# A change to a kernel

A Trainium2 kernel in raw Bass. Each change is traced through the code before it is run; then its result is given, and at the end why.

## The inputs

From the reference program:

~~~python
kernel_name = 'mk_decoder_preln_d1_seqx_r8_6ef2df'
~~~

The reference program's inputs, by name, type and shape:

~~~text
x: float32 [8, 256, 128]
ctx_1024: float32 [8, 1601, 128]
mask_Bx1x1xS2_ff0: float32 [8, 1, 1, 1601]
L0_attn_Wq: float32 [128, 128]
L0_attn_Wk: float32 [128, 128]
L0_attn_Wv: float32 [128, 128]
L0_attn_Wo: float32 [128, 128]
L0_attn_rel_emb: float32 [32, 16]
L0_xattn_cq_w: float32 [128, 128]
L0_xattn_cq_b: float32 [128]
L0_xattn_ck_w: float32 [128, 128]
L0_xattn_ck_b: float32 [128]
L0_xattn_cv_w: float32 [128, 128]
L0_xattn_cv_b: float32 [128]
L0_xattn_co_w: float32 [128, 128]
L0_xattn_co_b: float32 [128]
L0_xattn_co_g: float32 [128]
L0_xattn_co_be: float32 [128]
L0_xattn_sq_w: float32 [128, 128]
L0_xattn_sq_b: float32 [128]
L0_xattn_sk_w: float32 [128, 128]
L0_xattn_sk_b: float32 [128]
L0_xattn_sv_w: float32 [128, 128]
L0_xattn_sv_b: float32 [128]
L0_xattn_so_w: float32 [128, 128]
L0_xattn_so_b: float32 [128]
L0_xattn_so_g: float32 [128]
L0_xattn_so_be: float32 [128]
L0_xattn_fi_w: float32 [128, 512]
L0_xattn_fi_b: float32 [512]
L0_xattn_fo_w: float32 [512, 128]
L0_xattn_fo_b: float32 [128]
L0_xattn_fo_g: float32 [128]
L0_xattn_fo_be: float32 [128]
L0_ffn_w_gate: float32 [128, 8]
L0_ffn_w_gate_up: float32 [8, 128, 1024]
L0_ffn_w_down: float32 [8, 512, 128]
~~~

## The kernel

This version passes the check below. Parts that the changes do not touch are left out, as marked.

~~~python
import numpy as np
import concourse.bass as bass
from concourse import mybir
from contextlib import ExitStack
F32 = mybir.dt.float32
F32R = mybir.dt.float32r
BF16 = mybir.dt.bfloat16
U32 = mybir.dt.uint32
I32 = mybir.dt.int32
ALU = mybir.AluOpType
ACT = mybir.ActivationFunctionType
AX = mybir.AxisListType
B, S, D = 8, 256, 128
H, HD = 16, 8
NCTX = 1601
TOK = B * S
NT = TOK // 128
QT = S // 128
PAIRS = H // 2
TERMS_Q = (0, 0, 0, 1, 1, 2)
TERMS_K = (0, 1, 2, 0, 1, 0)
# ... lines 22 to 27 stand in the diff
FT = FF // 128
E = 8
RAWS = 4
SLOT_TILES = (2 * TOK + E * 127) // 128
EPS = 1e-5
NBUCKET = 32
NREL = 2 * S - 1
BW = S + 128
CTX_TILES = (NCTX + 127) // 128
LAST_BATCH = B - 1
MASK_COLS, MASK_REST = divmod(B * NCTX, 128)
# ... lines 39 to 43 left out
def head_selector():
    sel = np.zeros((128, 2, 2, 32), np.float32)
    for c in range(4):
        for parity in range(2):
            row = 2 * HD * parity + HD * (c % 2)
# ... lines 49 to 52 left out
class Build:
# ... lines 54 to 61 left out
    def sem(self, name, stack):
        self.names += 1
        if not self.sems:
            stack.callback(self.clear)
        self.sems.append(self.nc.alloc_semaphore(f"{name}_{self.names}"))
        return self.sems[-1]
# ... lines 68 to 71 left out
def allocate(k):
    nc = k.nc
    k.X = k.sb("X", [128, NT, D])
# ... lines 75 to 91 left out
    k.HALF = k.sb("HALF", [128, NT])
    k.BANK = [k.stack.enter_context(nc.psum_tensor(f"bank{i}", [128, 512], F32)) for i in range(8)]
# ... lines 94 to 98 left out
    k.dQ = [dram(f"q_parts{i}", [3, 2, HD, PAIRS, TOK], BF16) for i in range(3)]
    k.dK = [dram(f"k_parts{i}", [3, 2, HD, PAIRS, TOK], BF16) for i in range(3)]
    k.dC = dram("ctx_k_parts", [B, 3, 2, HD, PAIRS, NCTX], BF16)
    k.dX = dram("expert_tokens", [TOK, D], F32)
    k.dYS = dram("expert_rows", [2 * TOK + 128 * SLOT_TILES, D], F32)
    k.dMask = dram("mask_parts", [3, B * NCTX], BF16)
# ... lines 105 to 110 left out
def zeros(k, shape, ones=False):
    return bass.AP(tensor=k.ins["fills"].tensor, offset=int(ones) * (TOK // 2),
                   ap=[[0, n] for n in shape] + [[1, TOK // 2]])
def phase_setup(k):
    nc, I = k.nc, k.ins
    with ExitStack() as st:
# ... lines 117 to 125 left out
        mask = k.sb("mask", [128, MASK_COLS + MASK_REST], stack=st)
# ... lines 127 to 142 left out
                  bass.AP(tensor=I["mask"].tensor, offset=0, ap=[[MASK_COLS, 128], [1, MASK_COLS]])),
                 (mask[0:1, MASK_COLS:],
                  bass.AP(tensor=I["mask"].tensor, offset=128 * MASK_COLS, ap=[[MASK_REST, 1], [1, MASK_REST]])),
# ... lines 146 to 148 left out
        def _(sp):
            sp.wait_ge(mask_cleared, 1)
            for dst, src in loads:
                sp.dma_start(dst, src).then_inc(loaded, 16)
# ... lines 153 to 156 left out
            sp.dma_start(k.QP[ROW_MASK:ROW_MASK + 3, :, :, :].rearrange("r p s n -> r (p s) n").bitcast(F32),
                         zeros(k, [3, 2 * PAIRS], ones=True)).then_inc(stored, 16)
            sp.dma_start(k.KP[ROW_M:ROW_M + 3, :, :].bitcast(F32), zeros(k, [3, PAIRS], ones=True)).then_inc(stored, 16)
# ... lines 160 to 166 left out
        def _(pl):
            nc.gpsimd.memset(k.KP[96:128, :, :].bitcast(F32), 0.0).then_inc(cleared_pool, 1)
            pl.wait_ge(cleared_pool, 1)
            nc.gpsimd.memset(k.QP[:, 6:, :, :].bitcast(F32), 0.0).then_inc(cleared_pool, 1)
        @block.vector
        def _(v):
            nc.vector.memset(mask[:, MASK_COLS:], 0.0).then_inc(mask_cleared, 1)
            nc.vector.memset(k.HALF[:, :], -0.5)
            nc.vector.memset(k.QP[:, 0:6, :, :].bitcast(F32), 0.0).then_inc(cleared_v, 1)
# ... lines 176 to 195 left out
            for i in range(4):
                src = k.RING[2][:, 128 * i:128 * (i + 1)]
# ... lines 198 to 206 left out
        def _(pe):
# ... lines 208 to 217 left out
def phase_norm(k, src, dst, then_transpose=True):
    nc = k.nc
    with ExitStack() as st:
# ... lines 221 to 226 left out
        NG = NT // 4
        block = st.enter_context(nc.Block())
        @block.vector
        def _(v):
            def statistics(g):
                for t in range(4 * g, 4 * g + 4):
                    nc.vector.bn_stats(k.STAT[:, t, :], src[:, t, :]).then_inc(stats, 1)
# ... lines 234 to 251 left out
        def _(pl):
            for g in range(NG):
                four = slice(4 * g, 4 * g + 4)
                pl.wait_ge(eps_added, g + 1)
                nc.gpsimd.tensor_tensor(k.RSTD[:, four], k.RSTD[:, four], k.HALF[:, four], ALU.pow).then_inc(rstd, 1)
        @block.tensor
        def _(pe):
# ... lines 259 to 264 left out
        def _(act):
# ... lines 266 to 268 left out
def split_parts(eng, ns, sem, base, parts, x):
    ns.tensor_copy(parts[0], x).then_inc(sem, 1)
    eng.wait_ge(sem, base + 1)
    split_lower(eng, ns, sem, base + 1, parts, x)
def split_lower(eng, ns, sem, base, parts, x):
    ns.tensor_tensor(x, x, parts[0], ALU.subtract).then_inc(sem, 1)
    eng.wait_ge(sem, base + 1)
    ns.tensor_copy(parts[1], x).then_inc(sem, 1)
    eng.wait_ge(sem, base + 2)
    ns.tensor_tensor(parts[2], x, parts[1], ALU.subtract).then_inc(sem, 1)
def load_queries(k, sp, n, c, sem):
    dQ, tokens = k.dQ[n].ap().rearrange("a s d p n -> (a s d) p n"), slice(512 * c, 512 * (c + 1))
    for t, part in enumerate(TERMS_Q):
# ... lines 282 to 287 stand in the diff
        sp.dma_start(k.KP[r:r + TROWS * parts, :, tokens], dK[0:TROWS * parts, :, tokens]).then_inc(sem, 16)
def phase_projections(k, name, bq, bk, bv):
    nc = k.nc
    wq, n = WQ[name], {"A": 0, "S": 2}[name]
    items = [(what, c) for c in range(4) for what in "qk"]
    owner = [int(i in (2, 5)) for i in range(len(items))]
    turn = [owner[:i + 1].count(owner[i]) for i in range(len(items))]
    with ExitStack() as st:
        xf = k.sb("xf", [128, 4, 512], stack=st)
        parts = k.sb("parts", [128, 2, 3, TOK], BF16, stack=st)
# ... lines 298 to 305 left out
        def _(pe):
            for i, (what, c) in enumerate(items):
# ... lines 308 to 318 left out
        def _(act):
# ... lines 320 to 343 left out
        def _(v):
# ... lines 345 to 353 left out
        def _(pl):
# ... lines 355 to 357 left out
        def _(sp):
            made = 0
            if name == "S":
                sp.dma_start(k.QP[ROW_M:ROW_M + 3, :, :, :].rearrange("r p s n -> r (p s) n").bitcast(F32),
                         zeros(k, [3, 2 * PAIRS])).then_inc(stored, 16)
                made += 1
                sp.dma_start(k.KP[ROW_MASK:ROW_MASK + 3, :, :].bitcast(F32), zeros(k, [3, PAIRS])).then_inc(stored, 16)
# ... lines 365 to 376 left out
            sp.wait_ge(first_in, 16 * (len(K_RUNS) + 2 * len(TERMS_Q)))
NTILES = CTX_TILES
def batch_of(g):
    return divmod(g, PAIRS)
# ... lines 381 to 401 left out
def root(k, pl, g, eps_added, rstd):
    four = slice(4 * g, 4 * g + 4)
    pl.wait_ge(eps_added, g + 1)
    k.nc.gpsimd.tensor_tensor(k.RSTD[:, four], k.RSTD[:, four], k.HALF[:, four], ALU.pow).then_inc(rstd, 1)
def phase_self(k, name):
# ... lines 407 to 410 left out
    GRAIN, PM, SCORE = [k.BANK[0], k.BANK[1], k.PX], k.BANK[2], k.BANK[3:6]
# ... lines 412 to 426 left out
    turns = []
# ... lines 428 to 431 left out
    with ExitStack() as st:
# ... lines 433 to 437 left out
            y = k.sb("PT", [128, 4, 2 * S], stack=st)
# ... lines 439 to 441 left out
        PT = [xt[:, i, :] for i in range(4)] + [y[:, i, :] for i in range(4)]
        OT = more + [own[:, :]]
        MG = k.sb("MG", [128, 3, 2, 2, QT], stack=st)
        MN = k.sb("MN", [128, 3, 2, 2, QT], stack=st)
        MP = k.sb("MP", [128, 3, 8, 3], BF16, stack=st)
# ... lines 447 to 450 left out
        def sem(n):
            return k.sem(n, st)
        grain_made, grain_read, neg_ready, max_split = (sem(n) for n in
                                                        ("grain_made", "grain_read", "neg_ready", "max_split"))
        m_turned, m_rows, s_ready, exp_done = sem("m_turned"), sem("m_rows"), sem("s_ready"), sem("exp_done")
        pv_done, o_read, sums_turned = sem("pv_done"), sem("o_read"), sem("sums_turned")
        rec_done, sums_done = sem("rec_done"), sem("sums_done")
        qk_in = [sem(f"qk_in{c}") for c in range(4)]
        psum_cleared, zero_made = sem("psum_cleared"), sem("zero_made")
        bias_in = [sem(f"bias_in{p}") for p in range(PAIRS)] if bias else None
# ... lines 461 to 463 left out
        def copy_maxima(copy, eng, u):
            b, p = batch_of(2 * u)
            eng.wait_ge(m_turned, u + 1)
            copy(k.QP[ROW_M:ROW_M + 3, p:p + 2, :, b * S:(b + 1) * S],
                 PM[:, :].bitcast(BF16)[ROW_M:ROW_M + 3, :].rearrange("r (j s n) -> r j s n", j=2, s=2)
                 ).then_inc(m_rows, 1)
        @block.tensor
        def _(pe):
            def take_bank(what, n):
                if turn[what, n] >= 3:
                    old, m = turns[turn[what, n] - 3]
                    if old == "g":
                        pe.wait_ge(grain_read, m + 1)
                    else:
                        pe.wait_ge(sums_done, m + 1)
                return grain_bank(what, n)
            def grain(u, i):
                n = 4 * u + i
                b, p = batch_of(2 * u + i // 2)
                bank = take_bank("g", n)
                if b > 0 and b % 2 == 0 and p == 0 and i == 0:
                    pe.wait_ge(qk_in[b // 2], QK_LOADS)
                for qt in range(QT):
                    last = nc.tensor.matmul(bank[:, S * qt:S * (qt + 1)],
                                            k.QP[:, p, i % 2, b * S + 128 * qt:b * S + 128 * (qt + 1)],
                                            k.KP[:, p, b * S:(b + 1) * S], start=True, stop=True)
                last.then_inc(grain_made, 1)
            def scores(u, i):
                n, t = 4 * u + i, i % 2
                b, p = batch_of(2 * u + i // 2)
                if bias and b == 0 and t == 0:
                    pe.wait_ge(bias_in[p], 32)
                if i == 0:
                    pe.wait_ge(m_rows, u + 1)
                if n >= 3:
                    pe.wait_ge(exp_done, n - 2)
                bank = SCORE[n % 3]
                a = b * S + 128 * t
                last = nc.tensor.matmul(bank[:, :], k.KP[:, p, a:a + 128], k.QP[:, p, :, b * S:(b + 1) * S],
                                        start=True, stop=not bias)
                for part in range(2 if bias else 0):
                    last = nc.tensor.matmul(bank[:, :], k.FLIP[:, :],
                                            k.U[:, part, 2 * p:2 * p + 2, 128 - 128 * t:128 - 128 * t + S].bitcast(F32R),
                                            start=False, stop=(part == 1))
                last.then_inc(s_ready, 1)
            def values(u, i):
# ... lines 510 to 524 left out
            def max_rows(u, i):
                pe.wait_ge(max_split, 4 * (u + 1))
                if u > 0:
                    pe.wait_ge(m_rows, u)
# ... lines 529 to 533 left out
            def batch_sums(b, i):
                pe.wait_ge(o_read, PER_BATCH * (b + 1))
                head_sums(k, take_bank("c", b), ot, b).then_inc(sums_turned, 1)
            run(pe_plan, {"s": scores, "g": grain, "m": max_rows, "v": values, "c": batch_sums})
        @block.scalar
        def _(act):
            def exponentials(u, i):
                n = 4 * u + i
                act.wait_ge(s_ready, n + 1)
                if u >= 2:
                    act.wait_ge(pv_done, u - 1)
                nc.scalar.activation(PT[n % 8], SCORE[n % 3][:, :], ACT.Exp).then_inc(exp_done, 1)
            def read_sums(u, i):
# ... lines 547 to 549 left out
                nc.scalar.copy(OT[u % NO], k.PO[:, :]).then_inc(o_read, 1)
# ... lines 551 to 555 left out
        def _(v):
            nc.vector.memset(k.PO[:, :], 0.0).then_inc(psum_cleared, 1)
            def maxima(u, i):
                n, j, s = 4 * u + i, i // 2, i % 2
                p = (2 * u + j) % PAIRS
                if bias and u < PER_BATCH and s == 0:
                    v.wait_ge(bias_in[p], 32)
                if i == 0 and u >= 3:
                    if bias:
                        v.wait_ge(neg_ready, u - 2)
                    else:
                        v.wait_ge(max_split, 4 * (u - 2))
                if bias and n >= 2:
                    v.wait_ge(grain_read, n - 1)
                v.wait_ge(grain_made, n + 1)
                bank = grain_bank("g", n)
                if bias:
                    nc.vector.memset(TOUCH[0:1, n % 2:n % 2 + 1], 0.0)
                    for q in range(QT):
                        last = nc.vector.tensor_tensor_reduce(
                            out=JUNK[:, 2 * (n % 2) + q, :], in0=bank[:, S * q:S * (q + 1)],
                            in1=k.U[:, 0, 2 * p + s, 128 * q:128 * q + S][:, ::-1], scale=1.0, scalar=-3.0e38,
                            op0=ALU.add, op1=ALU.max, accum_out=MG[:, u % 3, j, s, q:q + 1])
                    last.then_inc(grain_read, 1)
                else:
                    nc.vector.tensor_reduce(MN[:, u % 3, j, s, :], bank[:, :].rearrange("p (q n) -> p q n", q=QT),
                                            AX.X, ALU.max, negate=True).then_inc(grain_read, 1)
# ... lines 583 to 588 left out
            def divide(b, i):
                bank = grain_bank("c", b)
# ... lines 591 to 593 left out
                nc.vector.reciprocal(REC, bank[:, S:2 * S]).then_inc(rec_done, 1)
# ... lines 595 to 604 left out
        def _(pl):
            nc.gpsimd.memset(ZERO[:, :], 0.0).then_inc(zero_made, 1)
            pl.wait_ge(zero_made, 1)
            def copy(out, x):
                return nc.gpsimd.tensor_tensor(out, x, ZERO[:, :].broadcast_to(list(x.shape)), ALU.add)
            def split_maxima(u, i):
# ... lines 611 to 617 left out
                parts = [MP[:, u % 3, :, a] for a in range(3)]
                copy(parts[0], x).then_inc(max_split, 1)
                pl.wait_ge(max_split, 4 * u + 1)
                nc.gpsimd.tensor_tensor(x, x, parts[0], ALU.subtract).then_inc(max_split, 1)
                pl.wait_ge(max_split, 4 * u + 2)
                copy(parts[1], x).then_inc(max_split, 1)
                pl.wait_ge(max_split, 4 * u + 3)
                nc.gpsimd.tensor_tensor(parts[2], x, parts[1], ALU.subtract).then_inc(max_split, 1)
            run(pool_plan, {"split": split_maxima})
        @block.sync
        def _(sp):
            if bias:
                for h in range(H):
                    src = bass.AP(tensor=k.dU.ap().tensor, offset=h * NREL, ap=[[1, 128], [H * NREL, 2], [1, BW]])
                    sp.dma_start(k.U[:, :, h, :], src).then_inc(bias_in[h // 2], 16)
            for c in range(1, 4):
                load_keys(k, sp, which, c, qk_in[c])
                load_queries(k, sp, which, c, qk_in[c])
V_BURSTS = (range(0, 4), range(4, 8), range(8, NTILES))
def cross_plan(p):
    T, G, LEAD = NTILES, 16, 3
    what, i = ("T", "T", "K", "K", "V", "V", None, None)[p], 2 * (p % 2)
    rounds = [(what, i, 0), (what, i + 1, 0)] if what else []
    bursts = {tiles[-1]: i for i, tiles in enumerate(V_BURSTS)}
# ... lines 642 to 648 stand in the diff
            if bursts[j] == 0 and p == 0:
                plan.append(("c", 0, 0))
# ... lines 651 to 663 stand in the diff
    return plan
def cross_steps(actions, plan=cross_plan):
    for step in range(-2, B * PAIRS + 1):
        b, p = divmod(step, PAIRS)
        for what, i, ahead in plan(p):
            if what not in actions:
                continue
            if what in ("T", "K", "V"):
                if 0 <= b < LAST_BATCH:
                    actions[what](b + 1, i)
            elif what == "c":
                if b > 0:
# ... lines 676 to 684 stand in the diff
    T, N, G = NTILES, NCTX, 16
# ... lines 686 to 692 stand in the diff
    GRAIN, RING = k.BANK[0:4], [k.BANK[4], k.BANK[5], k.PX]
    NG = len(GRAIN)
    TURNS = cross_ring()
    turn = {x: n for n, x in enumerate(TURNS)}
# ... lines 697 to 704 stand in the diff
        xt = k.XT[:, :].rearrange("p (r n) -> p r n", r=4)
        PT = [own[:, i, :] for i in range(NP - 2)] + [xt[:, 2, :], xt[:, 3, :]]
        KF = xt[:, 0:2, :]
        OT = k.sb("OT", [128, NO, S], stack=st)
        MG = k.sb("MG", [128, 4, 4, 4], stack=st)
        MN = k.sb("MN", [128, 4, 4], stack=st)
        MP = k.sb("MP", [128, 4, 4, 3], BF16, stack=st)
        REC = k.sb("REC", [128, S], stack=st)
        ZERO = k.sb("ZERO", [128, 1], stack=st)
        CN = k.sb("CN", [128, T, D], stack=st)
        CT = k.sb("CT", [128, T * 128], stack=st)
        KPARTS = k.sb("KPARTS", [128, 3, N], BF16, stack=st)
# ... lines 717 to 719 left out
        def sem(n):
            return k.sem(n, st)
        m_ready, m_read = sem("m_ready"), sem("m_read")
        neg_ready, max_split, m_turned, m_rows = sem("neg_ready"), sem("max_split"), sem("m_turned"), sem("m_rows")
        s_ready, exp_done, pv_done = sem("s_ready"), sem("exp_done"), sem("pv_done")
        o_read, sums_turned, rec_done, sums_done = sem("o_read"), sem("sums_turned"), sem("rec_done"), sem("sums_done")
        qk_in = [sem(f"qk_in{c}") for c in range(4)]
        vp_set, zero_made, psum_cleared = sem("vp_set"), sem("zero_made"), sem("psum_cleared")
        ctx_in, ctx_turned, ctx_t_taken = sem("ctx_in"), sem("ctx_turned"), sem("ctx_t_taken")
        k_made, k_taken, k_split, k_stored = sem("k_made"), sem("k_taken"), sem("k_split"), sem("k_stored")
# ... lines 730 to 736 stand in the diff
        kp_in = [sem(f"kp_in{p}") for p in range(PAIRS)]
        block = st.enter_context(nc.Block())
        @block.tensor
        def _(pe):
            def take_bank(what, unit, i):
                n = turn[what, unit, i]
                if n >= 3:
                    old, a, j = TURNS[n - 3]
                    if old == "s":
                        pe.wait_ge(exp_done, T * a + j + 1)
                    elif old == "m":
                        pe.wait_ge(m_rows, a + 1)
                    elif old == "c":
                        pe.wait_ge(sums_done, a + 1)
                    elif old == "T":
                        pe.wait_ge(ctx_t_taken, 4 * a + j + 1)
                    elif old == "K":
                        pe.wait_ge(k_taken, 4 * a + j + 1)
# ... lines 755 to 782 stand in the diff
                if i == 0:
                    if g > 0:
                        pe.wait_ge(o_read, g)
                    if p == 0:
# ... lines 787 to 805 stand in the diff
                pe.wait_ge(o_read, PAIRS * (b + 1))
                head_sums(k, take_bank("c", b, i), lambda g: OT[:, g % NO, :], b).then_inc(sums_turned, 1)
            def turn_context(b, i):
                if i == 0:
                    pe.wait_ge(ctx_in, 32 * (b + 1))
                bank = take_bank("T", b, i)
                for j, t in enumerate(fours[i]):
                    m = rows[t]
                    last = nc.tensor.transpose(bank[:, 128 * j:128 * j + m], CN[0:m, t, :], k.ID[0:m, 0:m])
                last.then_inc(ctx_turned, 1)
            def make_keys(b, i):
                if i == 0:
                    pe.wait_ge(ctx_t_taken, 4 * (b + 1))
                bank = take_bank("K", b, i)
                a, w = chunks[i]
                nc.tensor.matmul(bank[:, 0:w], k.WQK[:, WQ["C"] + 1, :], CT[:, a:a + w],
                                 start=True, stop=True).then_inc(k_made, 1)
            def make_values(b, i):
                bank = take_bank("V", b, i)
                for j, t in enumerate(fours[i]):
                    m = rows[t]
# ... lines 827 to 861 left out
            make_queries(1)
            make_keys(0, 3)
            for g in range(2, 4):
                turn_normed(g)
# ... lines 866 to 872 stand in the diff
            def exponentials(g, t):
                n = T * g + t
                act.wait_ge(s_ready, n + 1)
                if n >= NP:
                    old, tile = divmod(n - NP, T)
                    act.wait_ge(pv_done, NV * old + burst_of[tile] + 1)
                nc.scalar.activation(PT[n % NP][0:rows[t], :], bank_of("s", g, t)[0:rows[t], :],
                                     ACT.Exp).then_inc(exp_done, 1)
# ... lines 881 to 889 stand in the diff
                    act.wait_ge(sums_turned, (g - NO) // PAIRS + 1)
                nc.scalar.copy(OT[:, g % NO, :], k.PO[:, 0:S]).then_inc(o_read, 1)
            def take_turned(b, i):
                act.wait_ge(ctx_turned, 4 * b + i + 1)
                w = min(512, N - 512 * i)
                nc.scalar.copy(CT[:, 512 * i:512 * i + w], bank_of("T", b, i)[:, 0:w]).then_inc(ctx_t_taken, 1)
            def take_keys(b, i):
# ... lines 897 to 899 left out
                a, w = chunks[i]
                nc.scalar.activation(KF[:, i % 2, 0:w], bank_of("K", b, i)[:, 0:w], ACT.Identity,
                                     bias=k.COLS[:, COL["ck"]:COL["ck"] + 1]).then_inc(k_taken, 1)
            def take_first_keys(i):
# ... lines 904 to 906 left out
                a, w = chunks[i]
                for out in (KF0[:, i % 2, 0:w], KPARTS[:, 0, a:a + w]):
                    last = nc.scalar.activation(out, bank_of("K", 0, i)[:, 0:w], ACT.Identity,
                                                bias=k.COLS[:, COL["ck"]:COL["ck"] + 1])
                last.then_inc(k_taken, 1)
            def take_normed(g):
                act.wait_ge(y_turned, g + 1)
                nc.scalar.copy(k.XT[:, 512 * g:512 * (g + 1)], GRAIN[g][:, :]).then_inc(x_taken, 1)
            def take_queries(g):
                act.wait_ge(q_made, g + 1)
                for out in (QF[:, g, :], QPARTS[:, 0, 512 * g:512 * (g + 1)]):
                    last = nc.scalar.activation(out, GRAIN[g][:, :], ACT.Identity, scale=SCALE,
                                                bias=k.COLS[:, 8 + COL["cq"]:9 + COL["cq"]])
                last.then_inc(q_taken, 1)
            for i in range(4):
                take_turned(0, i)
# ... lines 923 to 929 left out
            take_first_keys(3)
            for g in range(2, 4):
                take_normed(g)
                take_queries(g)
# ... lines 934 to 951 stand in the diff
                    v.wait_ge(max_split, 4 * (g - 3))
                nc.vector.tensor_reduce(MN[:, g % 4, :], MG[:, g % 4, :, :], AX.X, ALU.max,
                                        negate=True).then_inc(neg_ready, 1)
            def divide(b, i):
                bank = bank_of("c", b, i)
                v.wait_ge(sums_turned, b + 1)
                nc.vector.reciprocal(REC[:, :], bank[:, S:2 * S]).then_inc(rec_done, 1)
                v.wait_ge(rec_done, b + 1)
                nc.vector.tensor_tensor(k.CAT[:, b * S:(b + 1) * S], bank[:, 0:S], REC[:, :],
                                        ALU.mult).then_inc(sums_done, 1)
            def take_values(b, i):
                bank = bank_of("V", b, i)
                v.wait_ge(v_made, 4 * b + i + 1)
                if i == 0 and b >= 2:
                    v.wait_ge(pv_done, NV * PAIRS * (b - 1))
                for j, t in enumerate(fours[i]):
                    m = rows[t]
                    last = nc.vector.tensor_tensor(VP[b % 2][0:m, t, :, 0:HD],
                                                   bank[0:m, 128 * j:128 * (j + 1)].rearrange("p (h d) -> p h d", h=H),
# ... lines 971 to 1002 left out
            v.wait_ge(late_in, 48)
# ... lines 1004 to 1007 left out
        def _(pl):
            nc.gpsimd.memset(ZERO[:, :], 0.0).then_inc(zero_made, 1)
            pl.wait_ge(zero_made, 1)
            def copy(out, x):
                return nc.gpsimd.tensor_tensor(out, x, ZERO[:, :].broadcast_to(list(x.shape)), ALU.add)
            def split_maxima(g, i):
# ... lines 1014 to 1016 left out
                x, parts = MN[:, g % 4, :], [MP[:, g % 4, :, a] for a in range(3)]
                copy(parts[0], x).then_inc(max_split, 1)
                pl.wait_ge(max_split, 4 * g + 1)
                nc.gpsimd.tensor_tensor(x, x, parts[0], ALU.subtract).then_inc(max_split, 1)
                pl.wait_ge(max_split, 4 * g + 2)
                copy(parts[1], x).then_inc(max_split, 1)
                pl.wait_ge(max_split, 4 * g + 3)
                nc.gpsimd.tensor_tensor(parts[2], x, parts[1], ALU.subtract).then_inc(max_split, 1)
            def split_keys(b, i):
# ... lines 1026 to 1030 left out
                x, parts = KF[:, i % 2, 0:w], [KPARTS[:, j, a:a + w] for j in range(3)]
                copy(parts[0], x).then_inc(k_split, 1)
                pl.wait_ge(k_split, done + 1)
                nc.gpsimd.tensor_tensor(x, x, parts[0], ALU.subtract).then_inc(k_split, 1)
                pl.wait_ge(k_split, done + 2)
                copy(parts[1], x).then_inc(k_split, 1)
                pl.wait_ge(k_split, done + 3)
                nc.gpsimd.tensor_tensor(parts[2], x, parts[1], ALU.subtract).then_inc(k_split, 1)
            def split_first_keys(i):
                a, w = chunks[i]
# ... lines 1041 to 1050 left out
            root(k, pl, 2, eps_added, rstd)
            nc.gpsimd.memset(VP[1][:, :, :, :], 1.0).then_inc(vp_set, 1)
            split_first_keys(2)
            root(k, pl, 3, eps_added, rstd)
            split_first_keys(3)
# ... lines 1056 to 1061 stand in the diff
            dC = k.dC.ap().rearrange("b a s d p n -> (b a s d) p n")
            full = NCTX // 128
            per_batch = 3 * TROWS
            def load_context(b):
                sp.dma_start(CN[:, 0:full, :], ctx[bass.ds(b * NCTX, full * 128), :]
                             .rearrange("(t p) d -> p t d", p=128)).then_inc(ctx_in, 16)
                sp.dma_start(CN[0:rows[full], full, :],
                             ctx[bass.ds(b * NCTX + full * 128, rows[full]), :]).then_inc(ctx_in, 16)
            def store_parts(b):
                if b == 0:
                    sp.wait_ge(k_first, 6)
                    sp.wait_ge(k_rest, 6)
                else:
                    sp.wait_ge(k_split, 16 * b)
                for a in range(3):
                    sp.dma_start(dC[bass.ds(b * per_batch + TROWS * a, TROWS), :, :].rearrange("r p n -> (r p) n"),
# ... lines 1078 to 1094 stand in the diff
            sp.wait_ge(q_split[0], 3)
            store_queries(0)
# ... lines 1097 to 1103 stand in the diff
            sp.wait_ge(q_split[0], 6)
            store_queries(1)
            for c in range(2, 4):
                sp.wait_ge(q_split[1], 3 * (c - 1))
                store_queries(c)
            for p in range(3, PAIRS):
# ... lines 1110 to 1116 stand in the diff
                    load_context(b + 2)
                store_parts(b + 1)
                for p in range(PAIRS):
                    sp.wait_ge(s_ready, T * (PAIRS * b + p + 1))
                    load_keys(b + 1, p)
def phase_output(k, o_weight, o_bias, residual, gain, beta, ffn=False, late=False):
    nc = k.nc
    with ExitStack() as st:
# ... lines 1125 to 1130 left out
        NG = NT // 4
        first_in = k.sem("first_in", st)
        block = st.enter_context(nc.Block())
        if ffn:
            @block.sync
            def _(sp):
# ... lines 1137 to 1141 left out
        if late:
            @block.sync
            def _(sp):
# ... lines 1145 to 1150 left out
        def _(pe):
# ... lines 1152 to 1186 left out
        def _(act):
# ... lines 1188 to 1200 left out
        def _(v):
            def join(g):
# ... lines 1203 to 1205 left out
                if gain is None:
                    nc.vector.tensor_tensor(k.X[:, four, :], ps, residual[:, four, :], ALU.add).then_inc(added, 1)
# ... lines 1208 to 1235 left out
            if ffn:
                v.wait_ge(done, NG)
                nc.vector.tensor_tensor(k.X[:, :, :], k.X[:, :, :], k.Y[:, :, :], ALU.add)
        @block.gpsimd
        def _(pl):
# ... lines 1241 to 1247 left out
            for g in range(NG):
                four = slice(4 * g, 4 * g + 4)
                pl.wait_ge(eps_added, g + 1)
                nc.gpsimd.tensor_tensor(k.RSTD[:, four], k.RSTD[:, four], k.HALF[:, four], ALU.pow).then_inc(rstd, 1)
# ... lines 1252 to 1265 left out
def phase_experts(k):
    nc = k.nc
    with ExitStack() as st:
# ... lines 1269 to 1322 left out
        G_BANK, U_BANK, Y_BANK = k.RING[0:2], k.RING[2:4], k.RING[6:8]
# ... lines 1324 to 1339 left out
        def _(sp):
# ... lines 1341 to 1346 left out
            rows = k.dYS.ap()[0:2 * TOK, :].rearrange("(t p c) d -> p t c d", p=128, c=2)
            for c in range(4):
                sp.dma_start(YF[:, 4 * c:4 * c + 4, :, :], rows[:, 4 * c:4 * c + 4, :, :]).then_inc(y_in[c], 16)
            out = k.out.rearrange("b (q p) d -> p (b q) d", p=128)
            for c in range(4):
                sp.wait_ge(added, c + 1)
                sp.dma_start(out[:, 4 * c:4 * c + 4, :], k.X[:, 4 * c:4 * c + 4, :]).then_inc(out_done, 16)
            sp.wait_ge(out_done, 64)
        @block.tensor
        def _(pe):
# ... lines 1357 to 1400 left out
            def down_products(j, e):
# ... lines 1402 to 1404 left out
                bank = Y_BANK[j % 2]
# ... lines 1406 to 1428 left out
        def _(act):
# ... lines 1430 to 1438 left out
            for c in range(2):
                half = slice(NT * c, NT * (c + 1))
# ... lines 1441 to 1470 left out
        def _(v):
# ... lines 1472 to 1476 left out
            V = nc.vector
# ... lines 1478 to 1586 left out
        def _(pl):
# ... lines 1588 to 1631 left out
            k.KP = k.sb("KP", [128, PAIRS, TOK], BF16, stack=st)
            k.QP = k.sb("QP", [128, PAIRS, 2, TOK], BF16, stack=st)
# ... lines 1634 to 1684 left out
~~~

## The check

Each version is built for the chip and then run in the instruction-level simulator with its race detector on. The run must end, and the outputs must be finite and agree with the reference within bounds. A version can fail by a data race, a semaphore race, a deadlock, NaN or inf, wrong values, a read of memory that it has not written, or a refusal by the build. The simulator fills memory that was never written with NaN and refuses most reads of bytes that still belong to an earlier tile.

## Change 1, to the kernel above

~~~diff
--- before.py
+++ after.py
@@ -22,6 +22,10 @@
 TROWS = 2 * HD
 ROW_M, ROW_MASK = TROWS * len(TERMS_Q), TROWS * len(TERMS_Q) + 3
 K_RUNS = ((0, 3), (3 * TROWS, 2), (5 * TROWS, 1))
+HALF, USED = 64, 54
+HALF_M, HALF_MASK = 32, 35
+HALF_Q = ((0, 0, 3), (24, 2, 1), (38, 1, 2))
+HALF_K = ((0, 0, 3), (24, 0, 1), (38, 0, 2))
 ONES = float(np.array([0x3F803F80], np.uint32).view(np.float32)[0])
 SCALE = float(HD) ** -0.5
 FF = 512
@@ -282,6 +286,13 @@
         for s in range(2):
             r, src = TROWS * t + HD * s, TROWS * part + HD * s
             sp.dma_start(k.QP[r:r + HD, :, s, tokens], dQ[src:src + HD, :, tokens]).then_inc(sem, 16)
+def load_half_queries(k, sp, n, c, sem):
+    for s in range(2):
+        for row, part, count in HALF_Q:
+            r = HALF * s + row
+            src = bass.AP(tensor=k.dQ[n].ap().tensor, offset=(2 * part + s) * HD * PAIRS * TOK + 512 * c,
+                          ap=[[0, count], [PAIRS * TOK, HD], [TOK, PAIRS], [1, 512]])
+            sp.dma_start(k.QP[r:r + HD * count, :, 0, 512 * c:512 * (c + 1)], src).then_inc(sem, 16)
 def load_keys(k, sp, n, c, sem):
     dK, tokens = k.dK[n].ap().rearrange("a s d p n -> (a s d) p n"), slice(512 * c, 512 * (c + 1))
     for r, parts in K_RUNS:
@@ -642,7 +653,10 @@
     plan = []
     for j in range(T):
         t = j + LEAD
-        plan.append(("s", t % T, t // T))
+        if t % T % 2 == 0:
+            plan.append(("s", t % T, t // T))
+        if t % T == T - 2:
+            plan.append(("h", T - 1, t // T))
         if j in (2, 5) and rounds:
             plan.append(rounds[j // 4])
         if j in bursts:
@@ -651,13 +665,13 @@
             if bursts[j] == 1:
                 plan.append(("m", 0, 1))
             plan.append(("v", bursts[j], 0))
-        plan += [("g", g, 2) for g in range(G * j // T, G * (j + 1) // T)]
+        plan += [("g", 2 * g, 2) for g in range(G // 2 * j // T, G // 2 * (j + 1) // T)]
     return plan + [("o", 0, 0), ("neg", 0, 2), ("split", 0, 2)]
 def vector_plan(p):
     plan = []
     for item in cross_plan(p):
         if item[0] in ("V", "c"):
-            at = [i for i, x in enumerate(plan) if x[0] == "g"][-2:]
+            at = [i for i, x in enumerate(plan) if x[0] == "g"][-1:]
             plan.insert(at[0] if at else len(plan), item)
         else:
             plan.append(item)
@@ -676,9 +690,12 @@
                     actions[what](b - 1, i)
             elif 0 <= step + ahead < B * PAIRS:
                 actions[what](step + ahead, i)
+def pieces_of(i):
+    return (i, i + 1) if i < NTILES - 1 else (i,)
 def cross_ring():
     turns = [(what, 0, i) for what in "TKV" for i in range(4)]
-    cross_steps({what: lambda unit, i, what=what: turns.append((what, unit, i)) for what in "smcTKV"})
+    cross_steps({what: lambda unit, i, what=what: turns.append((what, unit, i)) for what in "mcTKV"} |
+                {"s": lambda unit, i: turns.extend(("s", unit, n) for n in pieces_of(i))})
     return turns
 def phase_cross(k):
     nc = k.nc
@@ -686,7 +703,7 @@
     rows = [min(128, N - 128 * t) for t in range(T)]
     CW = (NCTX + 3) // 4
     chunks = [(c * CW, min(CW, N - c * CW)) for c in range(4)]
-    grains = [(s, qt, a, w) for s in range(2) for qt in range(QT) for a, w in chunks]
+    grains = [(s, qt, u, a, w) for qt in range(QT) for u, (a, w) in enumerate(chunks) for s in range(2)]
     NV = len(V_BURSTS)
     burst_of = {t: i for i, tiles in enumerate(V_BURSTS) for t in tiles}
     NP, NO = 8, 10
@@ -697,8 +714,8 @@
     def bank_of(what, unit, i):
         return RING[turn[what, unit, i] % 3]
     fours = [list(range(t, min(t + 4, T))) for t in range(0, T, 4)]
-    LOADS = 16 * (len(K_RUNS) + 1)
-    Q_LOADS = 16 * 2 * len(TERMS_Q)
+    LOADS = 16 * 2 * (len(HALF_K) + 1)
+    Q_LOADS = 16 * 2 * len(HALF_Q)
     with ExitStack() as st:
         VP = [k.sb(f"VP{i}", [128, T, H, HD + 1], stack=st) for i in range(2)]
         own = k.sb("PT", [128, NP - 2, 2 * S], stack=st)
@@ -730,7 +747,7 @@
         v_made, v_taken = sem("v_made"), sem("v_taken")
         k_first, q_made, q_taken, q_stored = sem("k_first"), sem("q_made"), sem("q_taken"), sem("q_stored")
         q_split = [sem("q_split_first"), sem("q_split_rest")]
-        maxima_zero, late_in = sem("maxima_zero"), sem("late_in")
+        rows_set, late_in, first_half = sem("rows_set"), sem("late_in"), sem("first_half")
         k_rest, projected, added, stats, meanvar = (sem(n) for n in ("k_rest", "projected", "added", "stats", "meanvar"))
         eps_added, rstd, normed, y_turned, x_taken = (sem(n) for n in
                                                       ("eps_added", "rstd", "normed", "y_turned", "x_taken"))
@@ -755,28 +772,45 @@
                     else:
                         pe.wait_ge(v_taken, 4 * a + j + 1)
                 return RING[n % 3]
-            def grain(g, u):
-                n = G * g + u
+            def grain(g, first):
+                n = G * g + first
                 b, p = batch_of(g)
-                s, qt, a, w = grains[u]
                 if n >= NG:
-                    pe.wait_ge(m_read, n - NG + 1)
+                    pe.wait_ge(m_read, n - NG + 2)
                 if n == 0:
-                    pe.wait_ge(maxima_zero, 16)
+                    pe.wait_ge(rows_set, 80)
                     pe.wait_ge(q_taken, 4)
-                if p == 0 and u == 0 and b % 2 == 0:
+                if p == 0 and first == 0 and b % 2 == 0:
                     pe.wait_ge(qk_in[b // 2], Q_LOADS)
-                if u == 0:
+                if first == 0:
                     pe.wait_ge(kp_in[p], LOADS * (b + 1))
-                nc.tensor.matmul(GRAIN[n % NG][:, 0:w], k.QP[:, p, s, b * S + 128 * qt:b * S + 128 * (qt + 1)],
-                                 k.KP[:, p, a:a + w], start=True, stop=True).then_inc(m_ready, 1)
-            def scores(g, t):
+                for u in (first, first + 1):
+                    s, qt, _, a, w = grains[u]
+                    half = slice(HALF * s, HALF * s + USED)
+                    nc.tensor.matmul(GRAIN[(G * g + u) % NG][:, 0:w],
+                                     k.QP[half, p, 0, b * S + 128 * qt:b * S + 128 * (qt + 1)],
+                                     k.KP[half, p, a:a + w], start=True, stop=True).then_inc(m_ready, 1)
+            def scores(g, i):
                 b, p = batch_of(g)
-                if t == 0:
+                if i == 0:
                     pe.wait_ge(m_rows, g + 1)
-                bank = take_bank("s", g, t)
-                nc.tensor.matmul(bank[0:rows[t], :], k.KP[:, p, 128 * t:128 * t + rows[t]],
-                                 k.QP[:, p, :, b * S:(b + 1) * S], start=True, stop=True).then_inc(s_ready, 1)
+                if i == T - 1:
+                    pe.wait_ge(first_half, g + 1)
+                    tile_product(g, i, 1, bank_of("s", g, i), 1).then_inc(s_ready, 1)
+                    return
+                banks = [take_bank("s", g, n) for n in pieces_of(i)]
+                for j in range(2):
+                    for s in range(2):
+                        last = tile_product(g, i + j, s, banks[s], j)
+                        if j == 1:
+                            last.then_inc(s_ready, 1)
+            def tile_product(g, t, s, bank, at):
+                b, p = batch_of(g)
+                half = slice(HALF * s, HALF * s + USED)
+                return nc.tensor.matmul(bank[0:rows[t], S * at:S * (at + 1)], k.KP[half, p, 128 * t:128 * t + rows[t]],
+                                        k.QP[half, p, 0, b * S:(b + 1) * S], start=True, stop=True)
+            def last_tile(g, i):
+                tile_product(g, i, 0, take_bank("s", g, i), 0).then_inc(first_half, 1)
             def values(g, i):
                 b, p = batch_of(g)
                 pe.wait_ge(exp_done, T * g + V_BURSTS[i][-1] + 1)
@@ -787,19 +821,21 @@
                         pe.wait_ge(v_taken, 4 * (b + 1))
                 for t in V_BURSTS[i]:
                     for s in range(2):
+                        n, at = (t - t % 2 + s, t % 2) if t < T - 1 else (t, s)
                         spans = [(t % 2, 0, S)] if t < T - 1 else [(0, 0, S // 2), (1, S // 2, S // 2)]
                         for half, q, w in spans:
                             c = 2 * half + s
                             last = nc.tensor.matmul(k.PO[32 * c:32 * c + HD + 1, q:q + w],
                                                     VP[b % 2][0:rows[t], t, 2 * p + s, :],
-                                                    PT[(T * g + t) % NP][0:rows[t], S * s + q:S * s + q + w],
+                                                    PT[(T * g + n) % NP][0:rows[t], S * at + q:S * at + q + w],
                                                     start=(t < 2), stop=(t >= T - 3), skip_group_check=True)
                 last.then_inc(pv_done, 1)
             def max_rows(g, i):
                 pe.wait_ge(max_split, 4 * (g + 1))
                 out = take_bank("m", g, i)[:, :].bitcast(BF16)
                 for j in range(4):
-                    last = nc.tensor.transpose(out[ROW_M:ROW_M + 3, 128 * j:128 * (j + 1)], MP[:, g % 4, j, :],
+                    r = HALF * (j // 2) + HALF_M
+                    last = nc.tensor.transpose(out[r:r + 3, 128 * (j % 2):128 * (j % 2 + 1)], MP[:, g % 4, j, :],
                                                k.IDB[:, :])
                 last.then_inc(m_turned, 1)
             def batch_sums(b, i):
@@ -866,7 +902,7 @@
                 make_queries(g)
             for i in range(4):
                 make_values(0, i)
-            cross_steps({"s": scores, "g": grain, "v": values, "m": max_rows, "c": batch_sums,
+            cross_steps({"s": scores, "h": last_tile, "g": grain, "v": values, "m": max_rows, "c": batch_sums,
                          "T": turn_context, "K": make_keys, "V": make_values})
         @block.scalar
         def _(act):
@@ -881,9 +917,11 @@
             def place_maxima(g, i):
                 b, p = batch_of(g)
                 act.wait_ge(m_turned, g + 1)
-                nc.scalar.copy(k.QP[ROW_M:ROW_M + 3, p, :, b * S:(b + 1) * S],
-                               bank_of("m", g, i)[:, :].bitcast(BF16)[ROW_M:ROW_M + 3, 0:2 * S]
-                               .rearrange("r (s n) -> r s n", s=2)).then_inc(m_rows, 1)
+                for s in range(2):
+                    half_m = slice(HALF * s + HALF_M, HALF * s + HALF_M + 3)
+                    last = nc.scalar.copy(k.QP[half_m, p, 0, b * S:(b + 1) * S],
+                                          bank_of("m", g, i)[:, :].bitcast(BF16)[half_m, 0:S])
+                last.then_inc(m_rows, 1)
             def read_sums(g, i):
                 act.wait_ge(pv_done, NV * (g + 1))
                 if g >= NO:
@@ -934,18 +972,22 @@
             act.wait_ge(q_stored, 16 * 4)
             act.wait_ge(k_first, 6)
             act.wait_ge(k_rest, 6)
-            cross_steps({"s": exponentials, "m": place_maxima, "o": read_sums, "T": take_turned, "K": take_keys})
+            def piece_exponentials(g, i):
+                for n in pieces_of(i):
+                    exponentials(g, n)
+            cross_steps({"s": piece_exponentials, "m": place_maxima, "o": read_sums, "T": take_turned, "K": take_keys})
         @block.vector
         def _(v):
             nc.vector.memset(k.PO[:, :], 0.0).then_inc(psum_cleared, 1)
-            def maxima(g, u):
-                n = G * g + u
-                s, qt, a, w = grains[u]
-                if u == 0 and g >= 4:
+            def maxima(g, first):
+                if first == 0 and g >= 4:
                     v.wait_ge(neg_ready, g - 3)
-                v.wait_ge(m_ready, n + 1)
-                nc.vector.tensor_reduce(MG[:, g % 4, 2 * s + qt, u % 4:u % 4 + 1], GRAIN[n % NG][:, 0:w],
-                                        AX.X, ALU.max).then_inc(m_read, 1)
+                for u in (first, first + 1):
+                    n = G * g + u
+                    s, qt, chunk, a, w = grains[u]
+                    v.wait_ge(m_ready, n + 1)
+                    nc.vector.tensor_reduce(MG[:, g % 4, 2 * s + qt, chunk:chunk + 1], GRAIN[n % NG][:, 0:w],
+                                            AX.X, ALU.max).then_inc(m_read, 1)
             def negate(g, i):
                 v.wait_ge(m_read, G * (g + 1))
                 if g >= 4:
@@ -1056,6 +1098,9 @@
             split_queries(2)
             split_queries(3)
             cross_steps({"split": split_maxima, "K": split_keys})
+            for g in range(B * PAIRS - PAIRS, B * PAIRS):
+                pl.wait_ge(s_ready, T * (g + 1))
+                nc.gpsimd.memset(k.QP[:, g % PAIRS, 0, :], 0.0)
         @block.sync
         def _(sp):
             ctx = k.ins["ctx"].rearrange("b n d -> (b n) d")
@@ -1078,17 +1123,25 @@
                                  KPARTS[:, a, :]).then_inc(k_stored, 16)
                 sp.wait_ge(k_stored, 48 * (b + 1))
             def load_keys(b, p):
-                for r, parts in K_RUNS:
-                    sp.dma_start(k.KP[r:r + TROWS * parts, p, 0:N],
-                                 dC[bass.ds(b * per_batch, TROWS * parts), p, :]).then_inc(kp_in[p], 16)
-                sp.dma_start(k.KP[ROW_MASK:ROW_MASK + 3, p, 0:N],
-                             k.dMask.ap()[:, bass.ds(b * NCTX, NCTX)]).then_inc(kp_in[p], 16)
+                for s in range(2):
+                    for row, part, count in HALF_K:
+                        r = HALF * s + row
+                        sp.dma_start(k.KP[r:r + HD * count, p, 0:N],
+                                     k.dC.ap()[b, part:part + count, s, :, p, :]).then_inc(kp_in[p], 16)
+                    r = HALF * s + HALF_MASK
+                    sp.dma_start(k.KP[r:r + 3, p, 0:N],
+                                 k.dMask.ap()[:, bass.ds(b * NCTX, NCTX)]).then_inc(kp_in[p], 16)
             def store_queries(c):
                 sp.dma_start(k.dQ[1].ap().rearrange("a s d p n -> (s d p) a n")[:, :, 512 * c:512 * (c + 1)],
                              QPARTS[:, :, 512 * c:512 * (c + 1)]).then_inc(q_stored, 16)
             load_context(0)
-            sp.dma_start(k.QP[ROW_M:ROW_M + 3, :, :, :].rearrange("r p s n -> r (p s) n").bitcast(F32),
-                         zeros(k, [3, 2 * PAIRS])).then_inc(maxima_zero, 16)
+            for s in range(2):
+                m, mask = HALF * s + HALF_M, HALF * s + HALF_MASK
+                sp.dma_start(k.QP[m:m + 3, :, 0, :].bitcast(F32), zeros(k, [3, PAIRS])).then_inc(rows_set, 16)
+                if s == 0:
+                    sp.dma_start(k.QP[mask:mask + 3, :, 0, :].bitcast(F32),
+                                 zeros(k, [3, PAIRS], ones=True)).then_inc(rows_set, 16)
+                sp.dma_start(k.KP[m:m + 3, :, :].bitcast(F32), zeros(k, [3, PAIRS], ones=True)).then_inc(rows_set, 16)
             sp.dma_start(k.ROWS, k.ins["row_vectors"].unsqueeze(0).broadcast_to([128, len(ROW), D])).then_inc(late_in, 16)
             sp.dma_start(k.FI, k.ins["fi_w"]).then_inc(late_in, 16)
             sp.dma_start(k.FO, k.ins["fo_w"].rearrange("(f p) n -> p f n", p=128)).then_inc(late_in, 16)
@@ -1097,7 +1150,7 @@
             sp.wait_ge(ctx_turned, 4)
             load_context(1)
             sp.wait_ge(q_stored, 16)
-            load_queries(k, sp, 1, 0, qk_in[0])
+            load_half_queries(k, sp, 1, 0, qk_in[0])
             store_parts(0)
             for p in range(3):
                 load_keys(0, p)
@@ -1110,7 +1163,7 @@
                 load_keys(0, p)
             sp.wait_ge(q_stored, 16 * 4)
             for c in range(1, 4):
-                load_queries(k, sp, 1, c, qk_in[c])
+                load_half_queries(k, sp, 1, c, qk_in[c])
             for b in range(LAST_BATCH):
                 sp.wait_ge(ctx_turned, 4 * (b + 2))
                 if b + 2 < B:
~~~

### Trace

1. The diff in order.
 - Constants: HALF=64, USED=54, HALF_M=32, HALF_MASK=35, and row runs HALF_Q and HALF_K.
 - `load_half_queries`: DMA from dQ into QP slot 0, rows 0.. and 64...
 - `cross_plan`, `vector_plan`: scores in pairs, new item "h", grains in pairs.
 - `pieces_of`, `cross_ring`: ring turns for pairs.
 - `grains` order, LOADS, Q_LOADS; semaphores `rows_set` and `first_half`.
 - PE: `grain`, `scores`, `tile_product`, `last_tile`, `values`, `max_rows`.
 - ACT: `place_maxima`, `piece_exponentials`. DVE: `maxima`. Pool: closing memsets of QP slot 0.
 - SP: `load_keys`, `rows_set` DMAs, query loads.

2. Row layout. Within a half, Q rows are 0-23 (part 0 three times), 24-31 (part 2), 38-53 (part 1 twice). K rows are 0-23 (parts 0,1,2), 24-31 (part 0), 38-53 (parts 0,1). The products are 00, 01, 02, 20, 10, 11, the six pairs of TERMS_Q and TERMS_K. Rows 32-34 carry maxima and 35-37 the mask, so 54 rows are used exactly.

3. Who writes each used row before `grain` reads it?
 - QP 32-34 and 96-98 get zeros, and QP 35-37 ones, by `rows_set` DMAs. KP 32-34 and 96-98 get ones.
 - QP 99-101 has no DMA here. 64+35=99=ROW_MASK, and setup filled `k.QP[ROW_MASK:ROW_MASK + 3, :, :, :]` with ones for both slots; no printed line before the cross phase rewrites them.
 - KP 35-37 and 99-101 come from dMask in `load_keys`.
 DMAs on `rows_set`: 3 for s=0 and 2 for s=1, 5*16=80, equal to the wait. Key loads: 2*(3+1)*16=128=LOADS. Query loads: 2*3*16=96=Q_LOADS. Rows 54-63 and 118-127 are not read.

4. DMA shapes. Query source is [count,8,8,512], destination [8*count,8,512]. The offset (2*part+s)*HD*PAIRS*TOK is right for [3,2,HD,PAIRS,TOK]; the walk is copy, d, pair, token, matching destination order. Key source is [count,8,N] against [8*count,N]. Element counts agree (24*8*512 both sides). Does an SBUF side step partitions in a later dim, which the Trainium skill's DMA page says mis-addresses? No: the destination keeps partitions in its leading dim, and the split is on the DRAM side. Whether the builder accepts unequal ranks is not shown by a printed line; this remains a residual risk rather than a finding.

5. Plan, by hand with t=j+3. j=1: s4; j=3: s6; j=5: s8; j=7: s10 then m; j=8: h; j=9: s12; j=10: s0 of g+1; j=12: s2 of g+1. Every pair appears once. Turns near the end are s10, s11, m, s12, s0', s1', s2', s3'. "h" takes the bank of turn s12 at j=8; could another ring turn fall between h and s12? Rounds are at j=2 and 5, bursts at 3, 7, 12, so only grains intervene.

6. Two row tiles in one bank? The Trainium skill's PSUM page says two TensorE writes from different row tiles into one bank collide. In `scores`, half s writes only `banks[s]`, two different ring banks. In `grain`, s=0 falls on even u and G=16, so even GRAIN banks hold row tile 0 and odd ones row tile 1. The last tile puts both halves in one bank: s=0 by `last_tile` with `first_half`, and s=1 only after `pe.wait_ge(first_half, g + 1)`. Completion is waited for, so no overlap remains.

7. Ring and grain reuse. Grain pair at n needs reads n-4 and n-3, so m_read >= n-2, which is n-NG+2. For n=4: 2 reads, banks 0 and 1 free. Ring: s1' sits three after m, so it waits m_rows of g+1, which ACT performs after exponentials 10 and 11; neither needs s1'. s12 waits the exponential of s10.

8. Deadlock through PT. Exponential n waits `pv_done` of n-8. Pieces 8-11 need tiles 0-3 (burst 0 at j=3). Pieces 0',1' need 5,6 (burst 1, j=7). Pieces 2',3' need 7 and 8; 8 is burst 2, on PE after s2' at j=12. PE issues s2',s3' needing exponentials s12 and s0', then runs burst 2, needing exp_done through piece 12. ACT waits only on that, so it proceeds. Burst boundaries 3|4 and 7|8 do not split a pair, so burst-of-piece also covers both tiles using a PT buffer.

9. Piece to tile in `values`. Piece t-t%2+s holds half s of both tiles, columns 256*(t%2). For t=5, s=1: n=5, at=1; scores wrote tile 5 half 1 to banks[1] at column 256. For t=12: n=12, at=s; scores used at 0 and 1. Right. s_ready rises once per piece: s=0 then s=1 on j=1. The TensorE page says matmuls end in program order, so counts fit `s_ready, n + 1`, and the j=0 matmul ended earlier.

10. Maxima. u=8*qt+2*chunk+s; MG index [2*s+qt, chunk] covers all 16 slots. The transpose for j writes rows 64*(j//2)+32, columns 128*(j%2): s=j//2, qt=j%2. ACT copies rows 32-34 and 96-98 at columns 0:256. Starts 32 and 96 are quadrant-aligned. The increment on the second copy covers the first, ScalarE being strict FIFO; PE waits `m_rows`. These writes follow `rows_set` through grain, max_split and m_turned.

11. KP reload: `sp.wait_ge(s_ready, T * (PAIRS * b + p + 1))`. The 13th increment is tile 12's s=1, after `first_half`. All reads of that pair are over; rows 32-34 and 96-98 are not overwritten.

12. What does phase S inherit? It zeroes QP ROW_M and KP ROW_MASK, the latter needed after cross masks, so S follows cross. S needs QP slot 0 zero outside its own query rows. Pool writes `k.QP[:, g % PAIRS, 0, :]` zero for g=56..63 after s_ready T*(g+1), each pair's final read; loads and ACT copies precede through qk_in and m_rows. Slot 1 was never written in cross. KP 102-117 now holds finite key parts, but QP there is zero (setup and the memset), so the product is zero. KP 96-98 stays ones; 0-95 are reloaded. QP mask rows of slot 0 become zero, harmless as S's KP mask rows are zero. Does the wait hang? Pool reaches it after all splits, so nothing depends on it.

13. DVE order. `vector_plan` inserts V and c before the last grain pair, equal to the former last two single grains; PE has already issued that pair. `maxima` waits m_ready for each in order. No cycle.

14. Weighing. No printed line produces a race, wrong row or cycle. The riskiest new access is the last tile's two row halves sharing a bank, closed by `pe.wait_ge(first_half, g + 1)`; next is QP slot 0 left for S, closed by the Pool memsets. The residual risk is a builder refusal of the unequal DMA shapes. The forecast is a pass.

Verdict before the run: it passes the check (chance of passing: 79 in 100).

### Result

The version passed the check.

## Why change 1 passed

A near version failed with a data race:

~~~text
PsumBankConflict: PSUM bank conflict (core 0): PE WRITE(bank5) and the earlier PE WRITE(bank5) both use PSUM bank 5, partitions 0-31, and nothing orders them: the earlier instruction is PE instruction #1498 and engine PE is only synchronized with PE instructions through #1482. PSUM collision: two Tensor Engine matmuls from different row tiles (stationary operands at SBUF partitions 0 and 64, tiling mode 64x128) write the same PSUM bank quadrant (partitions 0-64 and 0-64) without ordering. The PE array runs different row tiles of one tiling mode concurrently; on trn2 this is NRT error 1004 (PSUM_COLLISION) at 4 or more fp32 columns per matmul and silently wrong sums at 1-2 columns.
[cut]
~~~

From that version to this one:

~~~diff
--- before.py
+++ after.py
@@ -656,4 +656,6 @@
         if t % T % 2 == 0:
             plan.append(("s", t % T, t // T))
+        if t % T == T - 2:
+            plan.append(("h", T - 1, t // T))
         if j in (2, 5) and rounds:
             plan.append(rounds[j // 4])
@@ -746,5 +748,5 @@
         k_first, q_made, q_taken, q_stored = sem("k_first"), sem("q_made"), sem("q_taken"), sem("q_stored")
         q_split = [sem("q_split_first"), sem("q_split_rest")]
-        rows_set, late_in = sem("rows_set"), sem("late_in")
+        rows_set, late_in, first_half = sem("rows_set"), sem("late_in"), sem("first_half")
         k_rest, projected, added, stats, meanvar = (sem(n) for n in ("k_rest", "projected", "added", "stats", "meanvar"))
         eps_added, rstd, normed, y_turned, x_taken = (sem(n) for n in
@@ -793,14 +795,21 @@
                 if i == 0:
                     pe.wait_ge(m_rows, g + 1)
+                if i == T - 1:
+                    pe.wait_ge(first_half, g + 1)
+                    tile_product(g, i, 1, bank_of("s", g, i), 1).then_inc(s_ready, 1)
+                    return
                 banks = [take_bank("s", g, n) for n in pieces_of(i)]
-                for j in range(len(banks)):
+                for j in range(2):
                     for s in range(2):
-                        half, t = slice(HALF * s, HALF * s + USED), i + j
-                        bank, at = (banks[s], j) if i < T - 1 else (banks[0], s)
-                        last = nc.tensor.matmul(bank[0:rows[t], S * at:S * (at + 1)],
-                                                k.KP[half, p, 128 * t:128 * t + rows[t]],
-                                                k.QP[half, p, 0, b * S:(b + 1) * S], start=True, stop=True)
-                        if j == len(banks) - 1 and (i < T - 1 or s == 1):
+                        last = tile_product(g, i + j, s, banks[s], j)
+                        if j == 1:
                             last.then_inc(s_ready, 1)
+            def tile_product(g, t, s, bank, at):
+                b, p = batch_of(g)
+                half = slice(HALF * s, HALF * s + USED)
+                return nc.tensor.matmul(bank[0:rows[t], S * at:S * (at + 1)], k.KP[half, p, 128 * t:128 * t + rows[t]],
+                                        k.QP[half, p, 0, b * S:(b + 1) * S], start=True, stop=True)
+            def last_tile(g, i):
+                tile_product(g, i, 0, take_bank("s", g, i), 0).then_inc(first_half, 1)
             def values(g, i):
                 b, p = batch_of(g)
@@ -894,5 +903,5 @@
             for i in range(4):
                 make_values(0, i)
-            cross_steps({"s": scores, "g": grain, "v": values, "m": max_rows, "c": batch_sums,
+            cross_steps({"s": scores, "h": last_tile, "g": grain, "v": values, "m": max_rows, "c": batch_sums,
                          "T": turn_context, "K": make_keys, "V": make_values})
         @block.scalar
~~~

The easiest place to break is the last cross tile. `rows[t]` is 65 there. Half 0 is read from SBUF partitions 0.., half 1 from 64.., and `values` expects both in one PT piece (`(t, s)`), so both products go into one ring bank at columns 0 and 256.

The deciding rule comes from the PSUM page and from the message: TensorE writes from different row tiles of one tiling mode into one bank and quadrant must be ordered, disjoint columns included. Program order does not do that across row tiles.

The near version chose `(banks[0], s)` for the last tile and issued both halves back to back. Its message names row tiles at partitions 0 and 64, "64x128", partitions 0-64, bank5, with PE synchronized only through #1482 against #1498. The 65 partitions fit only that tile.

In the passing version `last_tile` ends with `.then_inc(first_half, 1)`, and the second half follows `pe.wait_ge(first_half, g + 1)`. All earlier pairs use `banks[s]`, each ring bank is taken again only after the waits in `take_bank`, and grains alternate banks by `s`, so no other pair of row tiles shares an unordered bank. Item "h" takes the ring turn of piece 12, and no other ring turn lies between them.

On a chip. No chip run of this version is shown, and a pass in the simulator leaves that open.

The trace in hindsight. The forecast was right. Step 6 decided it: `pe.wait_ge(first_half, g + 1)` orders the two row tiles, as the near version's message confirms.

One false detail, step 13: "equal to the former last two single grains". For "c" at j=3 the old plan had issued 16*3//13 = 3 grains, so the last two were 1 and 2; the new one has issued 8*3//13 = 1 pair, grains 0 and 1. For V at j=2 and j=5 the claim holds (grains 0, 1 and 4, 5). PE issued the pair earlier in each case, so no cycle follows.

The pass settles step 4's doubt about the unequal DMA ranks for the build.

To carry over. When a change splits the contraction rows of a matmul into row tiles, list every PSUM bank that two of them write, and check for a semaphore wait between the writes even where the columns are disjoint and both are on TensorE.
